# A change to a kernel

A Trainium2 kernel in raw Bass. Each change is traced through the code before it is run; then its result is given, and at the end why.

## The kernel

This version passes the check below. Parts that the changes do not touch are left out, as marked.

~~~python
import concourse.bass as bass
from concourse import mybir
from contextlib import ExitStack
from itertools import count
def gnn_two_layers(nc, A, out):
    fp32, bf16, i32 = mybir.dt.float32, mybir.dt.bfloat16, mybir.dt.int32
    ALU, ACT, AX = mybir.AluOpType, mybir.ActivationFunctionType, mybir.AxisListType
    P = 128
    N, D = A["x"].shape
    E = A["src"].shape[0]
    TY = A["L1_gnn_edge_emb"].shape[0]
    WIN = P - TY
    NT = -(-N // WIN)
    LAST = N - (NT - 1) * WIN
    GN = 4
    NG = NT // GN
# ... lines 17 to 20 left out
    BLK = 32
    FLD = 5
    NB = ER * ROW // BLK
    SG = 4
    RB = P // BLK
    SLOTS = (E + NT * (BLK - 1 + P - 1)) // P
    NGR = -(-SLOTS // SG)
    SLOTS = NGR * SG
    assert NGR % 2 == 1 and NGR % 3 == 2 and NGR <= P
    RC = -(-SLOTS * RB // P)
# ... lines 31 to 43 stand in the diff
        p, n = ap2.shape
        return ap2.rearrange("p (a n) -> p a n", a=1).to_broadcast([p, m, n])
    def bi(ap2, m):
        p, n = ap2.shape
        return ap2.rearrange("p (n a) -> p n a", a=1).to_broadcast([p, n, m])
    def prow(ap1, p):
        return ap1.rearrange("(a n) -> a n", a=1).to_broadcast([p, ap1.shape[0]])
    top = ExitStack()
    with top:
        def sbt(name, shape, dt, ctx=top):
            return ctx.enter_context(nc.sbuf_tensor(name, shape, dt))
        ps = top.enter_context(nc.psum_tensor("ps", [P, 8 * 512], fp32))
        x = sbt("x_sb", [WIN, NT * D], fp32)
        acc = sbt("acc", [P, (NT + 1) * 2 * P], fp32)
        ident = sbt("ident", [P, P], fp32)
        iof = sbt("iof", [P, P], fp32)
        pcol = sbt("pcol", [P, 1], fp32)
        srcs = sbt("srcs", [P, NGR * SG], i32)
        edgef = sbt("edgef", [P, NGR * 4 * SG], fp32)
# ... lines 63 to 73 left out
        rpart = halves[0:TY, 0:3 * D]
        ACW0 = 2 * WIN
        ACW1 = 2 * WIN + TY
        x3 = x[:, :].rearrange("p (t d) -> p t d", t=NT)
# ... lines 78 to 89 stand in the diff
            bpool = s("bpool", [WIN, D], fp32)
            bself = s("bself", [WIN, D], fp32)
# ... lines 92 to 120 left out
            wantf = s("wantf", [NGR, SG * RB], fp32)
            want_i = s("want_i", [NGR, SG * RB], i32)
# ... lines 123 to 130 stand in the diff
            flds3 = flds[0:NGR, :].rearrange("p (f e) -> p f e", f=FLD)
# ... lines 132 to 139 stand in the diff
            sd = s("sd", [WIN, GN], fp32)
            rs = s("rs", [WIN, GN], fp32)
# ... lines 142 to 150 left out
            late_in = sem("late1_in")
            vec_ready = sem("vec_ready")
            vec_taken = sem("vec_taken")
# ... lines 154 to 159 stand in the diff
            io_set = sem("io_set")
            id_set = sem("id_set")
# ... lines 162 to 172 left out
            nat_in = sem("nat_in")
            rows_ready = sem("rows_ready")
            rows_out = sem("rows_out")
# ... lines 176 to 200 left out
            def _(eng):
                eng.wait_ge(pads_set, 1)
                full = (ER - 1) * ROW
                for f, name, off in ((1, "dst", 0), (3, "dst", 1), (0, "src", 0), (2, "edge_type_16", 0)):
                    dst_cols = slice(f * ROW, (f + 1) * ROW)
                    eng.dma_start(nat_i[0:ER - 1, dst_cols],
                                  A[name][off:off + full].rearrange("(p e) -> p e", e=ROW)).then_inc(edges_in, 16)
                    eng.dma_start(nat_i[ER - 1:ER, f * ROW:f * ROW + EL - off],
                                  A[name][off + full:E].rearrange("(p e) -> p e", p=1)).then_inc(edges_in, 16)
# ... lines 210 to 215 stand in the diff
                eng.dma_start(bpool[:, :], prow(A["L0_gnn_b_pool"], WIN)).then_inc(bias_in, 16)
                eng.dma_start(bself[:, :], prow(A["L0_gnn_b_self"], WIN)).then_inc(bias_in, 16)
                eng.dma_start(bneigh[:, :], prow(A["L0_gnn_b_neigh"], WIN)).then_inc(bias_in, 16)
# ... lines 219 to 228 left out
                eng.dma_start(wins[:, :], win_d.rearrange("(a c) -> a c", a=1)).then_inc(want_in, 16)
                eng.wait_ge(recs_in, 16 * RC)
# ... lines 231 to 237 stand in the diff
                first = (SG * RB - 1) * FLD * BLK + last_dst
                with nc.allow_non_contiguous_dma(reason="one element of each group"):
# ... lines 240 to 249 stand in the diff
                eng.wait_ge(edges_in, 160)
                with nc.allow_non_contiguous_dma(reason="vectors of a few hundred elements as columns"):
                    for t, name in ((task, "L1_gnn_task_embedding"), (mab1, "L1_gnn_ma_b1"), (mab2, "L1_gnn_ma_b2"),
                                    (uab1, "L1_gnn_ua_b1"), (uab2, "L1_gnn_ua_b2"), (msgb, "L1_gnn_msg_b")):
                        eng.dma_start(t, A[name].rearrange("(k p) -> p k", p=P)).then_inc(params_in, 16)
# ... lines 255 to 281 left out
                def h0(i):
# ... lines 283 to 286 left out
                    for k in range(GN):
                        ins = eng.activation(h[:, k * D:(k + 1) * D], x[:, bass.ds((i * GN + k) * D, D)], ACT.Relu,
                                             scale=rs[:, k:k + 1], bias=nb[:, k:k + 1])
                    ins.then_inc(h_ready, 1)
                def turn(i):
                    eng.wait_ge(t_ready, i + 1)
                    src = bank(0, 2).rearrange("p (k c) -> p k c", k=GN)[:, :, 0:2 * WIN]
                    eng.activation(hT[:, :].rearrange("p (k c) -> p k c", k=GN), src, ACT.Copy).then_inc(hT_ready, 1)
# ... lines 295 to 309 left out
            def _(eng):
                eng.memset(ident[:, :], 0.0).then_inc(id_set, 1)
                eng.wait_ge(id_set, 1)
                eng.affine_select(out=ident[:, :], in_=ident[:, :], compare_op=ALU.not_equal, fill=1.0,
                                  base=0, pattern=[[-1, P]], channel_multiplier=1).then_inc(id_set, 1)
# ... lines 315 to 339 left out
            def _(eng):
# ... lines 341 to 388 left out
                for f in range(FLD):
                    for k in range(SG):
                        ins = eng.transpose(bank(f)[:, k * NGR:(k + 1) * NGR],
                                            flds[0:NGR, f * GW + k * P:f * GW + (k + 1) * P], ident[0:NGR, 0:NGR])
                    ins.then_inc(cols_ready, 1)
            @block.vector
# ... lines 395 to 400 stand in the diff
                eng.memset(ones[:, :], 1.0)
# ... lines 402 to 434 left out
                eng.scalar_tensor_tensor(out=blk4[:, :, 4, :], in0=be(same[:, :]), scalar=-2 * NPAD, in1=be(nat_f[:, 0:ROW]),
                                         op0=ALU.mult, op1=ALU.add).then_inc(blk_ready, 1)
                for w in range(1, NT + 1):
                    if w > 4:
# ... lines 439 to 445 stand in the diff
                eng.wait_ge(prep, next(step))
                eng.tensor_copy(s_i[:, :], s_f[:, :]).then_inc(starts_read, 1)
                eng.wait_ge(starts_read, 1)
                eng.tensor_scalar(fb_i[:, :], s_i[:, :], BLK.bit_length() - 1, None, ALU.arith_shift_right).then_inc(prep, 1)
# ... lines 450 to 527 left out
                w0b = bi(w0[:, :], P)
# ... lines 529 to 535 stand in the diff
                e4k = e4.rearrange("p (k e) -> p k e", k=SG)
# ... lines 537 to 543 stand in the diff
                    if f == 0:
                        eng.tensor_copy(srcs[:, :].rearrange("p (g k) -> p g k", k=SG), src)
                    else:
                        at = {3: 0, 4: 1, 2: 2, 1: 3}[f]
                        eng.tensor_copy(edgef4[:, :, at, :], src)
        def has(g):
            return not isinstance(g, int) or 0 <= g < NGR
        def wait(eng, sem, n):
            if not isinstance(n, int) or n > 0:
                eng.wait_ge(sem, n)
        def over_groups(eng, step, ring, lag, ahead=0, back=4):
            first = -(-back // ring) * ring
            turns = (NGR - ahead - first) // ring
            for g in range(first):
                step(g, g % ring, g // ring)
            with eng.Fori(0, turns) as i:
                for r in range(ring):
# ... lines 561 to 575 stand in the diff
            regs = [eng.alloc_register(name=f"win{n}_{k}") for k in range(SG)]
            eng.load(regs, wins[0:1, bass.ds(g * SG, SG)])
# ... lines 578 to 607 stand in the diff
            ab1, emb, rsb, rres = (up[0:TY, a:a + D] for a in (1024, 1280, 1536, 1792))
            rres2 = up[0:TY, 2048:2304]
            upb1 = up[0:WIN, 2304:2560]
            params_in = sem2("params2_in")
            rows_in = sem2("rows_in")
            late_in = sem2("late_in")
            tps = sem2("tps")
            tv = sem2("tv")
# ... lines 616 to 668 stand in the diff
                for k in range(2):
                    ins = eng.transpose(bank(0)[:, k * TY:(k + 1) * TY], emb[:, k * P:(k + 1) * P], ident[0:TY, 0:TY])
# ... lines 671 to 692 left out
                eng.wait_ge(tv, T_MC)
                for k in range(2):
                    eng.matmul(bank(5)[0:TY, 0:D], embT[:, k * TY:(k + 1) * TY], mc[:, k * D:(k + 1) * D], start=k == 0, stop=False)
                for jh in range(2):
# ... lines 697 to 736 stand in the diff
                eng.tensor_scalar(gain[:, :], gain[:, :], 0.5, 1.0, ALU.mult, ALU.add).then_inc(done, 1)
                eng.wait_ge(done, next(one))
# ... lines 739 to 767 left out
                eng.wait_ge(done, next(one))
                eng.tensor_copy(rpart[:, 2 * D:3 * D], rres2).then_inc(done, 1)
                eng.wait_ge(tps, 4)
                eng.tensor_tensor(c2[:, :], bank(6)[0:WIN, 0:D], upb1, ALU.add)
# ... lines 772 to 801 stand in the diff
            step(0)
            with eng.Fori(0, NG - 1 - ahead) as i:
# ... lines 804 to 807 left out
        with b3:
            def s(name, shape, dt):
                return sbt(name, shape, dt, b3)
            def sem(name):
                return b3.enter_context(nc.semaphore(name))
# ... lines 813 to 825 left out
            zeros = s("zeros", [P, GN * ACW0], fp32)
            zeroed = sem("zeroed_b")
# ... lines 828 to 833 stand in the diff
            rs_ready = sem("rs_ready_b")
# ... lines 835 to 854 left out
            def _(eng):
                def step(i):
                    if has_tiles(i):
                        to = ph_d[bass.ds(i * (GN * WIN), GN * WIN), :].rearrange("(k p) d -> p k d", p=WIN)
                        eng.wait_ge(h_ready, i + 1)
                        eng.sem_inc(hop_s, 1)
                        eng.dma_start(to[:, :, D:2 * D], h[:, :].rearrange("p (k d) -> p k d", k=GN)).then_inc(h_stored, 16)
# ... lines 862 to 868 stand in the diff
            def _(eng):
# ... lines 870 to 898 left out
            def _(eng):
                def step(i):
                    if has_tiles(i):
# ... lines 902 to 906 left out
                        for k in range(GN):
                            ins = eng.activation(h[:, k * D:(k + 1) * D], x[:, bass.ds((i * GN + k) * D, D)], ACT.Relu,
                                                 scale=rs[:, k:k + 1], bias=nb[:, k:k + 1])
                        ins.then_inc(h_ready, 1)
                    if has_tiles(i - 1):
# ... lines 912 to 927 left out
                        eng.sem_inc(hop_a, 1)
                        eng.activation(up[0:WIN, bass.ds((i - 1) * (GN * D), GN * D)], bank(6, 2)[0:WIN, :], ACT.Copy).then_inc(u_out, 1)
                over_tiles(eng, step)
            @block.gpsimd
# ... lines 932 to 937 stand in the diff
                    eng.sem_inc(hop_p, 1)
                    eng.tensor_copy(nT[:, :], acc[:, bass.ds(i * (GN * ACW0), GN * ACW0)]).then_inc(nt_ready, 1)
                    eng.wait_ge(nt_ready, i + 1)
                    eng.sem_inc(hop_p, 1)
                    eng.tensor_copy(acc[:, bass.ds(i * (GN * ACW0), GN * ACW0)], zeros[:, :])
# ... lines 943 to 983 left out
        with b4:
            RING = 6
            def ring4(name, shape, dt, n=RING):
                return [sbt(f"{name}{r}", shape, dt, b4) for r in range(n)]
            def sem4(name):
                return b4.enter_context(nc.semaphore(name))
            gath = [attw] + ring4("gath1_", [P, SG * 2 * D], fp32, RING - 1)
            curi = ring4("curi1_", [P, SG], i32)
# ... lines 992 to 998 left out
            cur_ready = sem4("cur_ready1")
            got = [sem4(f"got1_{r}") for r in range(RING)]
# ... lines 1001 to 1017 left out
                def step(g, r, n):
                    wait(eng, hot_ready, g - 1)
                    key_r = key[r % 2]
                    eng.dma_start(key_r[0:WIN, :], prow(node_row_d[bass.ds(g * GW, GW)], WIN)).then_inc(key_in[r % 2], 16)
                    eng.dma_start(key_r[WIN:P, :], prow(type_row_d[bass.ds(g * GW, GW)], TY)).then_inc(key_in[r % 2], 16)
# ... lines 1023 to 1025 left out
                def step(g, r, n):
                    eng.wait_ge(cur_ready, g + 1)
                    wait(eng, sums_ready, g - 5)
                    eng.sem_inc(hop_p, 1)
                    for k in range(SG):
                        eng.indirect_dma_start(gath[r][:, k * 2 * D:(k + 1) * 2 * D], None, ph_d[:, :],
                                               bass.IndirectOffsetOnAxis(ap=curi[r][:, k:k + 1], axis=0)).then_inc(got[r], 16)
# ... lines 1033 to 1137 left out
        with b5:
            def s(name, shape, dt):
                return sbt(name, shape, dt, b5)
            def sem(name):
                return b5.enter_context(nc.semaphore(name))
# ... lines 1143 to 1217 left out
                def step(i):
                    if has_tiles(i + 1):
                        add_c2(i + 1)
                    eng.wait_ge(h1_in, i * 16 + 16)
                    hg = h1[:, :].rearrange("p (k d) -> p k d", k=GN)
                    eng.tensor_tensor(hg, hg, bc(upb2[:, :], GN), ALU.add).then_inc(hb_ready, 1)
                    xg = x3[:, bass.ds(i * GN, GN), :]
                    eng.tensor_tensor(xg, xg, bc(lnb[:, :], GN), ALU.add).then_inc(xb_ready, 1)
# ... lines 1226 to 1355 left out
def kernel(**inputs):
# ... lines 1357 to 1367 left out
    for i, (shape, dtype) in enumerate(_OUTS):
        dt = _mybir.dt.from_np(_np.dtype(dtype))
        outs.append(nc.dram_tensor(f"out_{i}_dram", shape, dt, kind="ExternalOutput").ap())
# ... lines 1371 to 1373 left out
~~~

## The check

Each version is built for the chip and then run in the instruction-level simulator with its race detector on. The run must end, and the outputs must be finite and agree with the reference within bounds. A version can fail by a data race, a semaphore race, a deadlock, NaN or inf, wrong values, a read of memory that it has not written, or a refusal by the build. The simulator fills memory that was never written with NaN and refuses most reads of bytes that still belong to an earlier tile.

## Change 1, to the kernel above

~~~diff
--- before.py
+++ after.py
@@ -31,13 +31,23 @@
     NPAD = 4000.0
     NEG = 3.0e38
     GW = SG * P
+    CH = -(-E // P)
+    CL = E - (P - 1) * CH
+    BJ = 8
+    NBJ = -(-CH // BJ)
+    HJ = 8
+    NHJ = -(-CH // HJ)
+    GJ = 4
+    NGJ = -(-CH // GJ)
+    assert 0 < CL <= CH
+    hist_d = nc.dram_tensor("hist_d", [P * CH + 1, D], fp32, kind="Internal").ap()
+    link_d = nc.dram_tensor("link_d", [P], fp32, kind="Internal").ap()
     blocks_d = nc.dram_tensor("blocks_d", [NB + 1, FLD * BLK], fp32, kind="Internal").ap()
     want_d = nc.dram_tensor("want_d", [RC * P], i32, kind="Internal").ap()
     rec_d = nc.dram_tensor("rec_d", [RC * P, FLD * BLK], fp32, kind="Internal").ap()
     win_d = nc.dram_tensor("win_d", [SLOTS], i32, kind="Internal").ap()
     node_row_d = nc.dram_tensor("node_row_d", [SLOTS * P], bf16, kind="Internal").ap()
     type_row_d = nc.dram_tensor("type_row_d", [SLOTS * P], bf16, kind="Internal").ap()
-    start_row_d = nc.dram_tensor("start_row_d", [SLOTS * P], bf16, kind="Internal").ap()
     hp_d = nc.dram_tensor("hp_d", [NT * WIN, D], fp32, kind="Internal").ap()
     ph_d = nc.dram_tensor("ph_d", [NT * WIN, 2 * D], fp32, kind="Internal").ap()
     def bc(ap2, m):
@@ -78,12 +88,27 @@
         edgef4 = edgef[:, :].rearrange("p (g f k) -> p g f k", g=NGR, f=4)
         def bank(b, n=1):
             return ps[:, b * 512:(b + n) * 512]
+        mc = sbt("mc", [P, 2 * D], fp32)
+        em = sbt("em", [TY, D], fp32)
+        c2 = sbt("c2", [WIN, D], fp32)
+        upw2 = sbt("upw2", [P, 2 * D], fp32)
+        w2b = sbt("w2b", [P, D], fp32)
+        b2c = sbt("b2c", [P, 1], fp32)
+        esc = sbt("esc", [P, 1], fp32)
+        chains = ExitStack()
+        chain_src = sbt("chain_src", [P, CH], i32, chains)
+        chain_dst = sbt("chain_dst", [P, CH], i32, chains)
+        chain_w = sbt("chain_w", [P, CH], fp32, chains)
+        chain_next = sbt("chain_next", [P, 1], i32, chains)
+        chain_prev = sbt("chain_prev", [P, 1], i32, chains)
+        first_sems = []
         b1 = ExitStack()
         with b1:
             def s(name, shape, dt):
                 return sbt(name, shape, dt, b1)
             def sem(name):
-                return b1.enter_context(nc.semaphore(name))
+                first_sems.append(nc.alloc_semaphore(name))
+                return first_sems[-1]
             wraw = s("wraw", [P, 3 * 2 * D], fp32)
             wpT = s("wpT", [P, 2 * D], fp32)
             wsT = s("wsT", [P, 2 * D], fp32)
@@ -123,8 +148,8 @@
             want_pad = s("want_pad", [1, RC * P - SLOTS * RB], i32)
             want = s("want", [P, RC], i32)
             recs = s("recs", [P, RC * FLD * BLK], fp32)
-            nat = s("nat", [NGR, SG * RB * FLD * BLK], fp32)
-            nat4 = nat[:, :].rearrange("p (b f e) -> p b f e", f=FLD, e=BLK)
+            nat = acc[0:NGR, 0:SG * RB * FLD * BLK]
+            nat4 = nat.rearrange("p (b f e) -> p b f e", f=FLD, e=BLK)
             prev = s("prev", [NGR, 1], fp32)
             dsts = s("dsts", [NGR, GW + 1], fp32)
             flds = s("flds", [P, FLD * GW], fp32)
@@ -132,8 +157,6 @@
             junk = flds[:, 0:4 * ROW]
             row_n = s("row_n", [NGR, GW], bf16)
             row_t = s("row_t", [NGR, GW], bf16)
-            row_s = s("row_s", [NGR, GW], bf16)
-            eqp = s("eqp", [NGR, GW], fp32)
             st = s("st", [WIN, GN * 6], fp32)
             mv = s("mv", [WIN, GN * 2], fp32)
             ve = s("ve", [WIN, GN], fp32)
@@ -154,6 +177,7 @@
             pads_set = sem("pads_set")
             x_pad = sem("x_pad")
             edges_in = sem("edges_in")
+            chain_in = sem("chain_in")
             x_in = sem("x_in")
             w_in = sem("w_in")
             bias_in = sem("bias_in")
@@ -210,6 +234,15 @@
                 w1 = A["edge_weight1"].rearrange("e o -> (e o)")
                 eng.dma_start(nat_w[0:ER - 1, :], w1[0:full].rearrange("(p e) -> p e", e=ROW)).then_inc(edges_in, 16)
                 eng.dma_start(nat_w[ER - 1:ER, 0:EL], w1[full:E].rearrange("(p e) -> p e", p=1)).then_inc(edges_in, 16)
+                most = (P - 1) * CH
+                for t, a in ((chain_src, A["src"]), (chain_dst, A["dst"]), (chain_w, w1)):
+                    eng.dma_start(t[0:P - 1, :], a[0:most].rearrange("(p e) -> p e", e=CH)).then_inc(chain_in, 16)
+                    eng.dma_start(t[P - 1:P, 0:CL], a[most:E].rearrange("(p e) -> p e", p=1)).then_inc(chain_in, 16)
+                rows_of = A["dst"][0:most].rearrange("(p e) -> p e", e=CH)
+                with nc.allow_non_contiguous_dma(reason="one element of each run"):
+                    eng.dma_start(chain_next[0:P - 2, :], rows_of[1:P - 1, 0:1]).then_inc(chain_in, 16)
+                    eng.dma_start(chain_next[P - 2:P - 1, :], A["dst"][most:most + 1].rearrange("(p e) -> p e", e=1)).then_inc(chain_in, 16)
+                    eng.dma_start(chain_prev[1:P, :], rows_of[:, CH - 1:CH]).then_inc(chain_in, 16)
                 for n, name in enumerate(("L0_gnn_W_pool", "L0_gnn_W_self", "L0_gnn_W_neigh")):
                     eng.dma_start(wraw[:, n * 2 * D:(n + 1) * 2 * D].rearrange("p (o i) -> p o i", o=2),
                                   A[name].rearrange("(o p) i -> p o i", p=P)).then_inc(w_in, 16)
@@ -231,7 +264,7 @@
                 eng.dma_start(rec_d.rearrange("(c p) f -> p c f", p=P),
                               recs[:, :].rearrange("p (c f) -> p c f", c=RC)).then_inc(recs_out, 16)
                 eng.wait_ge(recs_out, 16)
-                eng.dma_start(nat[:, :], rec_d[0:SLOTS * RB, :].rearrange("(g b) f -> g (b f)", g=NGR)).then_inc(nat_in, 16)
+                eng.dma_start(nat, rec_d[0:SLOTS * RB, :].rearrange("(g b) f -> g (b f)", g=NGR)).then_inc(nat_in, 16)
                 last_dst = 1 * BLK + BLK - 1
                 per = SG * RB * FLD * BLK
                 flat = rec_d.rearrange("r f -> (r f)")
@@ -240,10 +273,11 @@
                     eng.dma_start(prev[1:NGR, :],
                                   flat[0:(NGR - 1) * per].rearrange("(g c) -> g c", c=per)[:, first:first + 1])\
                        .then_inc(nat_in, 16)
-                eng.wait_ge(rows_ready, 3)
-                for d, t in ((node_row_d, row_n), (type_row_d, row_t), (start_row_d, row_s)):
+                eng.wait_ge(rows_ready, 2)
+                for d, t in ((node_row_d, row_n), (type_row_d, row_t)):
                     eng.dma_start(d.rearrange("(g e) -> g e", g=NGR), t[:, :]).then_inc(rows_out, 16)
-                eng.wait_ge(rows_out, 48)
+                eng.wait_ge(rows_out, 32)
+                eng.wait_ge(chain_in, 144)
             @block.scalar
             def _(eng):
                 eng.wait_ge(x_pad, 1)
@@ -395,6 +429,11 @@
             def _(eng):
                 eng.memset(nat_i[:, :].rearrange("p (f e) -> p f e", f=4)[:, 0:3:2, :], 0)
                 eng.memset(nat_i[:, :].rearrange("p (f e) -> p f e", f=4)[:, 1:4:2, :], int(NPAD))
+                eng.memset(chain_src[:, :], 0)
+                eng.memset(chain_dst[:, :], int(NPAD))
+                eng.memset(chain_w[:, :], 0.0)
+                eng.memset(chain_next[:, :], int(NPAD))
+                eng.memset(chain_prev[:, :], -1)
                 eng.memset(nat_w[:, :], 0.0).then_inc(pads_set, 1)
                 eng.memset(x[:, (NT - 1) * D:NT * D], 0.0).then_inc(x_pad, 1)
                 eng.memset(cnt[:, :], 0.0)
@@ -439,7 +478,6 @@
                         eng.wait_ge(cnt_ready, w - 4)
                     eng.tensor_scalar(junk[0:ER, w % 4 * ROW:(w % 4 + 1) * ROW], nat_f[:, 0:ROW], float(w * WIN), 0.0,
                                       ALU.is_lt, ALU.add, accum_out=cnt[:, w:w + 1]).then_inc(cnt_ready, 1)
-                eng.memset(acc[:, :], 0.0)
                 eng.wait_ge(starts_ready, 1)
                 eng.wait_ge(cnt_ready, NT)
                 eng.tensor_copy(s_f[:, :], bank(3)[0:NGR, 0:NT + 1]).then_inc(prep, 1)
@@ -529,7 +567,6 @@
                 eng.wait_ge(prep, next(step))
                 eng.tensor_tensor(flds3[:, 1, :].rearrange("p (k e) -> p k e", k=SG),
                                   dsts[:, 1:GW + 1].rearrange("p (k e) -> p k e", k=SG), w0b, ALU.subtract)
-                eng.tensor_tensor(eqp[:, :], dsts[:, 1:GW + 1], dsts[:, 0:GW], ALU.is_equal)
                 e4 = flds3[:, 4, :]
                 eng.tensor_copy(e4.rearrange("p (b e) -> p b e", e=BLK), nat4[:, :, 4, :]).then_inc(prep, 1)
                 eng.wait_ge(prep, next(step))
@@ -537,7 +574,6 @@
                 eng.tensor_tensor(e4k, e4k, w0b, ALU.subtract).then_inc(flds_ready, 1)
                 eng.tensor_copy(row_n[:, :], flds3[:, 1, :]).then_inc(rows_ready, 1)
                 eng.tensor_copy(row_t[:, :], flds3[:, 2, :]).then_inc(rows_ready, 1)
-                eng.tensor_scalar(row_s[:, :], eqp[:, :], -1.0, NEG, ALU.add, ALU.mult).then_inc(rows_ready, 1)
                 for f in range(FLD):
                     eng.wait_ge(cols_ready, f + 1)
                     src = bank(f)[:, 0:SG * NGR].rearrange("p (k g) -> p g k", k=SG)
@@ -561,15 +597,6 @@
                     step(i * ring + (first + r), r, i + first // ring)
             for g in range(first + turns * ring, NGR + lag):
                 step(g, g % ring, g // ring)
-        qw = sbt("qw", [P, (NT + 1) * 3 * D], bf16)
-        qw3 = qw[:, :].rearrange("p (w c) -> p w c", w=NT + 1)
-        mc = sbt("mc", [P, 2 * D], fp32)
-        em = sbt("em", [TY, D], fp32)
-        c2 = sbt("c2", [WIN, D], fp32)
-        upw2 = sbt("upw2", [P, 2 * D], fp32)
-        w2b = sbt("w2b", [P, D], fp32)
-        b2c = sbt("b2c", [P, 1], fp32)
-        esc = sbt("esc", [P, 1], fp32)
         load_no = count()
         def windows(eng, g):
             n = next(load_no)
@@ -578,30 +605,70 @@
             return [eng.snap(r, donate=True, min_val=0, max_val=NT) for r in regs]
         b2 = ExitStack()
         with b2:
-            def s2(name, shape, dt):
-                return [sbt(f"{name}{r}", shape, dt, b2) for r in range(2)]
+            def s(name, shape, dt):
+                return sbt(name, shape, dt, b2)
+            def s2(name, shape, dt, n=2):
+                return [sbt(f"{name}{r}", shape, dt, b2) for r in range(n)]
             def sem2(name):
                 return b2.enter_context(nc.semaphore(name))
-            gath = s2("gath", [P, SG * D], fp32)
-            curi = s2("curi", [P, SG], i32)
-            gw = s2("gw", [P, SG * D], fp32)
-            mask = s2("mask", [P, GW], bf16)
-            scan = s2("scan", [P, 2 * GW], fp32)
-            rowm = s2("rowm", [P, SG * D], fp32)
-            ends = s2("ends", [P, SG * WIN], fp32)
-            cur_ready = sem2("cur_ready")
-            got = [sem2(f"got{r}") for r in range(2)]
-            mask_in = [sem2(f"mask_in{r}") for r in range(2)]
+            RINGG = 6
+            RINGH = 2
+            own = s("own", [P, CH], fp32)
+            low = s("low", [P, CH], fp32)
+            quo = s("quo", [P, CH], fp32)
+            tail = s("tail", [P, CH], fp32)
+            smask = s("smask", [P, CH], fp32)
+            node_b = s("node_b", [P, CH], bf16)
+            win_b = s("win_b", [P, CH], bf16)
+            place_i = s("place_i", [P, CH], i32)
+            part_i = s("part_i", [P, CH], i32)
+            off = s("off", [P, CH], fp32)
+            hi_b = s("hi_b", [P, CH], bf16)
+            lo_b = s("lo_b", [P, CH], bf16)
+            iob = s("iob", [P, P], bf16)
+            edge = s("edge", [P, 16], fp32)
+            gath = s2("gath", [P, GJ * D], fp32, RINGG)
+            hist = s2("hist", [P, HJ * D], fp32, RINGH)
+            first_state = s("first_state", [P, D], fp32)
+            zrow = s("zrow", [1, D], fp32)
+            node_hot = s2("node_hot", [P, BJ * WIN], bf16)
+            win_hot = s2("win_hot", [P, BJ * NT], bf16)
+            win_pos = s2("win_pos", [P, BJ * 2 * NT], bf16)
+            end_f = s("end_f", [WIN, NT], fp32)
+            end_z = s("end_z", [WIN, NT], fp32)
+            end_i = s("end_i", [WIN, NT], i32)
+            keep = s("keep", [WIN, NT], fp32)
+            tied_b = s("tied_b", [P, WIN], fp32)
+            tied_w = s("tied_w", [P, NT], fp32)
+            tied = s("tied", [P, NT * WIN], fp32)
+            link = s("link", [P, P], fp32)
+            run = s("run", [P, 2 * (P + 1)], fp32)
+            carry = s("carry", [P, D], fp32)
+            ngb = [gath[r][0:WIN, :] for r in range(2)]
+            prep2 = sem2("prep2")
+            io_set2 = sem2("io_set2")
+            got = [sem2(f"got{r}") for r in range(RINGG)]
             gw_ready = sem2("gw_ready")
+            stepped = sem2("stepped")
+            saved = [sem2(f"saved{r}") for r in range(RINGH)]
+            hot_made = sem2("hot_made")
+            hot_used = sem2("hot_used")
+            ends_in = sem2("ends_in")
+            ends_out = sem2("ends_out")
+            tied_ready = sem2("tied_ready")
+            tied_in = sem2("tied_in")
+            link_set = sem2("link_set")
+            link_out = sem2("link_out")
+            link_in = sem2("link_in")
             turned = sem2("turned")
-            scanned = sem2("scanned")
+            ran = sem2("ran")
             unturned = sem2("unturned")
-            rows_back = sem2("rows_back")
-            ends_ready = sem2("ends_ready")
-            selected = sem2("selected")
-            summed = sem2("summed")
-            hop_p2 = sem2("hop_p2")
-            hop_a2 = sem2("hop_a2")
+            carried = sem2("carried")
+            ngot = [sem2(f"ngot{r}") for r in range(2)]
+            chosen = sem2("chosen")
+            merged = sem2("merged")
+            n_turned = sem2("n_turned")
+            n_put = sem2("n_put")
             v3 = sbt("v3", [P, 2], fp32, b2)
             c1 = sbt("c1", [P, 2], fp32, b2)
             vw, ubB, taskB, c1B, embT = (up[:, a:b] for a, b in ((0, 512), (512, 736), (736, 768), (768, 800), (800, 832)))
@@ -616,53 +683,69 @@
             done = sem2("done_b")
             T_TASK, T_EMB, T_VW, T_MC = range(1, 5)
             block = b2.enter_context(nc.Block())
+            def state_at(j):
+                return hist[j // HJ % RINGH][:, j % HJ * D:(j % HJ + 1) * D]
+            def row_at(j):
+                return gath[j // GJ % RINGG][:, j % GJ * D:(j % GJ + 1) * D]
+            def in_batch(q):
+                return min(BJ, CH - q * BJ)
             @block.sync
             def _(eng):
                 eng.dma_start(emb, A["L1_gnn_edge_emb"]).then_inc(params_in, 16)
                 eng.dma_start(ab1, prow(A["L1_gnn_att_b1"], TY)).then_inc(rows_in, 16)
                 eng.dma_start(upb1, prow(A["L1_gnn_up_b1"], WIN)).then_inc(rows_in, 16)
-                def step(g, r, n):
-                    wait(eng, scanned, (g - 1) * 2)
-                    eng.dma_start(mask[r][:, :], prow(start_row_d[bass.ds(g * GW, GW)], P)).then_inc(mask_in[r], 16)
-                over_groups(eng, step, 2, 0, back=6)
                 eng.dma_start(upw2[:, :].rearrange("p (k n) -> p k n", n=D),
                               A["L1_gnn_up_W2"].rearrange("(k p) n -> p k n", p=P)).then_inc(late_in, 16)
                 eng.dma_start(w2b[:, :], prow(A["L1_gnn_att_W2"].rearrange("d o -> (d o)"), P)).then_inc(late_in, 16)
                 eng.dma_start(b2c[:, :], prow(A["L1_gnn_att_b2"], P)).then_inc(late_in, 16)
                 eng.dma_start(esc[:, :], prow(A["L1_gnn_edge_scale"], P)).then_inc(late_in, 16)
-                eng.wait_ge(done, 10)
-                eng.dma_start(qw3[WIN:P, :, :], bc(rpart, NT + 1)).then_inc(late_in, 16)
-                eng.wait_ge(late_in, 80)
+                eng.wait_ge(link_set, 1)
+                eng.dma_start(link_d.rearrange("(p o) -> p o", o=1), edge[:, 6:7]).then_inc(link_out, 16)
+                eng.dma_start(hist_d[P * CH:P * CH + 1, :], zrow[:, :]).then_inc(link_out, 16)
+                eng.wait_ge(link_out, 32)
+                eng.dma_start(link[:, :], prow(link_d, P)).then_inc(link_in, 16)
+                for q in range(NHJ):
+                    j0, j1 = q * HJ, min(CH, (q + 1) * HJ)
+                    eng.wait_ge(stepped, j1)
+                    eng.dma_start(hist_d[0:P * CH, :].rearrange("(p j) f -> p (j f)", p=P)[:, j0 * D:j1 * D],
+                                  hist[q % RINGH][:, 0:(j1 - j0) * D]).then_inc(saved[q % RINGH], 16)
+                eng.wait_ge(late_in, 64)
             @block.gpsimd
             def _(eng):
-                def step(g, r, n):
-                    eng.wait_ge(cur_ready, g + 1)
-                    wait(eng, gw_ready, g - 1)
-                    eng.sem_inc(hop_p2, 1)
-                    for k in range(SG):
-                        eng.indirect_dma_start(gath[r][:, k * D:(k + 1) * D], None, hp_d[:, :],
-                                               bass.IndirectOffsetOnAxis(ap=curi[r][:, k:k + 1], axis=0)).then_inc(got[r], 16)
-                over_groups(eng, step, 2, 0, back=6)
+                numbers = sorted(old.num for old in first_sems)
+                assert numbers == list(range(numbers[0], numbers[-1] + 1))
+                eng.sem_clear(range(numbers[0], numbers[-1] + 1))
+                eng.iota(place_i[:, :], [[1, CH]], base=1, channel_multiplier=CH).then_inc(io_set2, 1)
+                for q in range(NGJ):
+                    if q >= RINGG:
+                        eng.wait_ge(stepped, (q - RINGG + 1) * GJ)
+                    for j in range(q * GJ, min(CH, (q + 1) * GJ)):
+                        eng.indirect_dma_start(row_at(j), None, hp_d[:, :],
+                                               bass.IndirectOffsetOnAxis(ap=chain_src[:, j:j + 1], axis=0)).then_inc(got[q % RINGG], 16)
+                for r in range(RINGH):
+                    eng.wait_ge(saved[r], 16 * len(range(r, NHJ, RINGH)))
+                eng.wait_ge(link_out, 32)
+                eng.wait_ge(ends_out, 1)
+                for i in range(NG):
+                    if i >= 2:
+                        eng.wait_ge(n_turned, i - 1)
+                    for k in range(GN):
+                        t = i * GN + k
+                        eng.indirect_dma_start(ngb[i % 2][:, k * D:(k + 1) * D], None, hist_d[:, :],
+                                               bass.IndirectOffsetOnAxis(ap=end_i[:, t:t + 1], axis=0)).then_inc(ngot[i % 2], 16)
             @block.scalar
             def _(eng):
-                for r in range(2):
-                    eng.activation(curi[r][:, :], srcs[:, r * SG:(r + 1) * SG], ACT.Copy).then_inc(cur_ready, 1)
-                def step(g, r, n):
-                    if has(g):
-                        eng.wait_ge(got[r], (n + 1) * (16 * SG))
-                        wait(eng, turned, g - 1)
-                        eng.sem_inc(hop_a2, 1)
-                        for k in range(SG):
-                            ins = eng.activation(gw[r][:, k * D:(k + 1) * D], gath[r][:, k * D:(k + 1) * D], ACT.Copy,
-                                                 scale=edgef[:, bass.ds(g * (4 * SG) + k, 1)])
-                        ins.then_inc(gw_ready, 1)
-                    if has(g + 2):
-                        eng.activation(curi[r][:, :], srcs[:, bass.ds(g * SG + 2 * SG, SG)], ACT.Copy).then_inc(cur_ready, 1)
-                    if has(g - 2):
-                        wait(eng, selected, g - 3)
-                        eng.wait_ge(unturned, g - 1)
-                        eng.activation(rowm[r][:, :], bank(4, 2), ACT.Copy).then_inc(rows_back, 1)
-                over_groups(eng, step, 2, 2, 2, back=6)
+                for j in range(CH):
+                    q = j // GJ
+                    if j % GJ == 0:
+                        eng.wait_ge(got[q % RINGG], (q // RINGG) * (16 * GJ) + 16 * min(GJ, CH - q * GJ))
+                    eng.activation(row_at(j), row_at(j), ACT.Copy, scale=chain_w[:, j:j + 1]).then_inc(gw_ready, 1)
+                eng.wait_ge(unturned, 1)
+                eng.activation(carry[:, :], bank(5)[:, 0:D], ACT.Copy).then_inc(carried, 1)
+                for i in range(NG):
+                    eng.wait_ge(n_turned, i + 1)
+                    eng.activation(acc[:, i * GN * ACW0:(i + 1) * GN * ACW0].rearrange("p (k c) -> p k c", k=GN),
+                                   bank(4 + 2 * (i % 2), 2).rearrange("p (k c) -> p k c", k=GN)[:, :, 0:ACW0], ACT.Copy).then_inc(n_put, 1)
             @block.tensor
             def _(eng):
                 eng.wait_ge(params_in, 16)
@@ -697,40 +780,65 @@
                     ins = eng.matmul(bank(5)[0:TY, 0:D], c1B[:, jh * TY:(jh + 1) * TY], upw1[:, (2 + jh) * D:(3 + jh) * D],
                                      start=False, stop=jh == 1)
                 ins.then_inc(tps, 1)
-                eng.wait_ge(tv, T_MC + 1)
-                def step(g, r, n):
-                    if has(g):
-                        wait(eng, scanned, (g - 1) * 2)
-                        eng.wait_ge(gw_ready, g + 1)
-                        for k in range(SG):
-                            for hf in range(2):
-                                ins = eng.transpose(bank(2 * r + hf)[:, k * P:(k + 1) * P],
-                                                    gw[r][:, k * D + hf * P:k * D + hf * P + P], ident[:, :])
-                        ins.then_inc(turned, 1)
-                    if has(g - 1):
-                        wait(eng, rows_back, g - 1)
-                        eng.wait_ge(scanned, g * 2)
-                        for k in range(SG):
-                            for hf in range(2):
-                                ins = eng.transpose(bank(4, 2)[:, k * D + hf * P:k * D + hf * P + P],
-                                                    scan[1 - r][:, hf * GW + k * P:hf * GW + (k + 1) * P], ident[:, :])
-                        ins.then_inc(unturned, 1)
-                    if has(g - 3):
-                        eng.wait_ge(ends_ready, g - 2)
-                        eng.wait_ge(rows_back, g - 2)
-                        for k in range(SG):
-                            if k % 2 == 0:
-                                wait(eng, summed, (g - 4) * SG + k + 2 if not isinstance(g, int) or g > 3 else 0)
-                            for hf in range(2):
-                                ins = eng.matmul(bank(6, 2)[:, k * 256 + hf * WIN:k * 256 + (hf + 1) * WIN],
-                                                 rowm[1 - r][:, k * D + hf * P:k * D + hf * P + P],
-                                                 ends[1 - r][:, k * WIN:(k + 1) * WIN], start=True, stop=True)
-                        ins.then_inc(selected, 1)
-                over_groups(eng, step, 2, 3, back=6)
+                for q in range(NBJ):
+                    eng.wait_ge(hot_made, q + 1)
+                    for k in range(in_batch(q)):
+                        j = q * BJ + k
+                        ins = eng.matmul(bank(2)[0:WIN, 0:2 * NT], node_hot[q % 2][:, k * WIN:(k + 1) * WIN],
+                                         win_pos[q % 2][:, k * 2 * NT:(k + 1) * 2 * NT], start=j == 0, stop=j == CH - 1)
+                    ins.then_inc(hot_used, 1)
+                ins = eng.matmul(bank(3)[0:WIN, 0:NT], tied_b[:, :], tied_w[:, :], start=True, stop=True)
+                ins.then_inc(ends_in, 1)
+                eng.wait_ge(stepped, CH)
+                for hf in range(2):
+                    ins = eng.transpose(bank(4)[:, hf * P:(hf + 1) * P], state_at(CH - 1)[:, hf * P:(hf + 1) * P], ident[:, :])
+                ins.then_inc(turned, 1)
+                eng.wait_ge(ran, 2)
+                for hf in range(2):
+                    ins = eng.transpose(bank(5)[:, hf * P:(hf + 1) * P], run[:, hf * (P + 1):hf * (P + 1) + P], ident[:, :])
+                ins.then_inc(unturned, 1)
+                eng.wait_ge(carried, 1)
+                def choose(i):
+                    if i >= 2:
+                        eng.wait_ge(merged, i - 1)
+                    for k in range(GN):
+                        t = i * GN + k
+                        ins = eng.matmul(bank(2 * (i % 2), 2)[0:WIN, k * D:(k + 1) * D], tied[:, t * WIN:(t + 1) * WIN], carry[:, :],
+                                         start=True, stop=True)
+                    ins.then_inc(chosen, 1)
+                def turn(i):
+                    eng.wait_ge(merged, i + 1)
+                    if i >= 2:
+                        eng.wait_ge(n_put, i - 1)
+                    for k in range(GN):
+                        for hf in range(2):
+                            ins = eng.transpose(bank(4 + 2 * (i % 2), 2)[:, k * 256 + hf * WIN:k * 256 + (hf + 1) * WIN],
+                                                ngb[i % 2][:, k * D + hf * P:k * D + hf * P + P], ident[0:WIN, 0:WIN])
+                    ins.then_inc(n_turned, 1)
+                eng.wait_ge(ends_out, 1)
+                choose(0)
+                for i in range(NG):
+                    if i + 1 < NG:
+                        choose(i + 1)
+                    turn(i)
             @block.vector
             def _(eng):
+                step = count(1)
+                def after(ins):
+                    ins.then_inc(prep2, 1)
+                    eng.wait_ge(prep2, next(step))
+                eng.memset(zrow[:, :], 0.0)
+                eng.memset(run[:, :], 0.0)
+                eng.memset(first_state[:, :], 0.0)
+                eng.tensor_copy(iob[:, :], iof[:, :])
+                eng.tensor_copy(edge[:, 0:1], chain_prev[:, :])
+                eng.tensor_copy(edge[:, 1:2], chain_next[:, :])
+                after(eng.tensor_copy(own[:, :], chain_dst[:, :]))
+                eng.memset(smask[:, 0:1], -NEG)
+                eng.tensor_tensor(tail[:, 0:CH - 1], own[:, 0:CH - 1], own[:, 1:CH], ALU.not_equal)
+                after(eng.tensor_tensor(tail[:, CH - 1:CH], own[:, CH - 1:CH], edge[:, 1:2], ALU.not_equal))
+                after(eng.tensor_scalar(smask[:, 1:CH], tail[:, 0:CH - 1], -NEG, None, ALU.mult))
                 one = count(1)
-                eng.memset(qw[:, NT * 3 * D:(NT + 1) * 3 * D], 0.0)
                 for k in range(2):
                     ins = eng.tensor_copy(taskB[:, k * TY:(k + 1) * TY], task[:, k:k + 1].to_broadcast([P, TY]))
                 ins.then_inc(tv, 1)
@@ -772,30 +880,106 @@
                 eng.tensor_copy(mc[:, :], bank(7)).then_inc(tv, 1)
                 eng.wait_ge(tps, 5)
                 eng.tensor_copy(em[:, :], bank(5)[0:TY, 0:D]).then_inc(tv, 1)
-                def step(g, r, n):
-                    if has(g - 4):
-                        w = windows(eng, g - 4)
-                        eng.wait_ge(selected, g - 3)
-                    for k in range(SG):
-                        if has(g - 4):
-                            to = acc[:, bass.ds(w[k] * ACW0, ACW0)]
-                            wait(eng, summed, (g - 4) * SG + k)
-                            eng.tensor_tensor(to, bank(6, 2)[:, k * 256:k * 256 + ACW0], to, ALU.add).then_inc(summed, 1)
-                        if has(g - 2):
-                            ins = eng.tensor_scalar(ends[r][:, k * WIN:(k + 1) * WIN], iof[:, 0:WIN],
-                                                    edgef[:, bass.ds((g - 2) * (4 * SG) + SG + k, 1)], None, ALU.is_equal)
-                    if has(g - 2):
-                        ins.then_inc(ends_ready, 1)
-                    if has(g):
-                        eng.wait_ge(mask_in[r], (n + 1) * 16)
-                        wait(eng, unturned, g - 1)
-                        wait(eng, scanned, g * 2)
-                        eng.wait_ge(turned, g + 1)
-                        for hf in range(2):
-                            start = 0.0 if isinstance(g, int) and g == 0 else scan[1 - r][:, (hf + 1) * GW - 1:(hf + 1) * GW]
-                            eng.tensor_tensor_scan(scan[r][:, hf * GW:(hf + 1) * GW], mask[r][:, :], bank(2 * r + hf),
-                                                   start, ALU.add, ALU.max).then_inc(scanned, 1)
-                over_groups(eng, step, 2, 4, back=6)
+                def chain(j):
+                    if j % HJ == 0 and j // HJ >= RINGH:
+                        q = j // HJ
+                        eng.wait_ge(saved[q % RINGH], 16 * (q // RINGH))
+                    if j > 0:
+                        eng.wait_ge(stepped, j)
+                    eng.wait_ge(gw_ready, j + 1)
+                    eng.scalar_tensor_tensor(out=state_at(j), in0=state_at(j - 1) if j else first_state[:, :],
+                                             scalar=smask[:, j:j + 1], in1=row_at(j), op0=ALU.add, op1=ALU.max).then_inc(stepped, 1)
+                def split_nodes():
+                    after(eng.tensor_scalar(quo[:, :], own[:, :], 1.0 / WIN, 0.5 / WIN - 0.5, ALU.mult, ALU.add))
+                    after(eng.tensor_copy(part_i[:, :], quo[:, :]))
+                    after(eng.tensor_copy(quo[:, :], part_i[:, :]))
+                    after(eng.scalar_tensor_tensor(out=low[:, :], in0=quo[:, :], scalar=float(-WIN), in1=own[:, :],
+                                                   op0=ALU.mult, op1=ALU.add))
+                    eng.wait_ge(io_set2, 1)
+                    after(eng.tensor_scalar(off[:, :], low[:, :], 0.0, None, ALU.is_lt))
+                    after(eng.tensor_tensor(quo[:, :], quo[:, :], off[:, :], ALU.subtract))
+                    after(eng.tensor_scalar(off[:, :], low[:, :], float(WIN), None, ALU.is_ge))
+                    after(eng.tensor_tensor(quo[:, :], quo[:, :], off[:, :], ALU.add))
+                    after(eng.scalar_tensor_tensor(out=low[:, :], in0=quo[:, :], scalar=float(-WIN), in1=own[:, :],
+                                                   op0=ALU.mult, op1=ALU.add))
+                    eng.tensor_copy(node_b[:, :], low[:, :])
+                    eng.tensor_copy(edge[:, 9:10], quo[:, 0:1])
+                    after(eng.tensor_scalar(part_i[:, :], place_i[:, :], 8, None, ALU.arith_shift_right))
+                    eng.tensor_copy(hi_b[:, :], part_i[:, :])
+                    after(eng.scalar_tensor_tensor(out=lo_b[:, :], in0=part_i[:, :], scalar=-256.0, in1=place_i[:, :],
+                                                   op0=ALU.mult, op1=ALU.add))
+                    after(eng.scalar_tensor_tensor(out=quo[:, :], in0=quo[:, :], scalar=1.0, in1=tail[:, :], op0=ALU.add, op1=ALU.mult))
+                    after(eng.tensor_scalar(win_b[:, :], quo[:, :], -1.0, None, ALU.add))
+                def links():
+                    eng.tensor_tensor(edge[:, 2:3], own[:, 0:1], edge[:, 0:1], ALU.is_equal)
+                    eng.tensor_tensor(edge[:, 3:4], own[:, 0:1], own[:, CH - 1:CH], ALU.is_equal)
+                    after(eng.tensor_scalar(edge[:, 4:5], tail[:, CH - 1:CH], -1.0, 1.0, ALU.mult, ALU.add))
+                    eng.tensor_tensor(edge[:, 5:6], edge[:, 2:3], edge[:, 3:4], ALU.mult)
+                    after(eng.tensor_tensor(edge[:, 7:8], edge[:, 3:4], edge[:, 4:5], ALU.mult))
+                    eng.tensor_scalar(edge[:, 6:7], edge[:, 5:6], -1.0, NEG, ALU.add, ALU.mult).then_inc(link_set, 1)
+                    after(eng.tensor_scalar(edge[:, 7:8], edge[:, 7:8], -1.0, 1.0, ALU.mult, ALU.add))
+                    after(eng.tensor_tensor(edge[:, 8:9], edge[:, 7:8], edge[:, 2:3], ALU.mult))
+                def tie():
+                    first = slice(0, 1)
+                    eng.tensor_scalar(tied_b[:, :], iof[:, 0:WIN], low[:, first], None, ALU.is_equal)
+                    eng.tensor_scalar(tied_w[:, :], iof[:, 0:NT], edge[:, 9:10], edge[:, 8:9], ALU.is_equal, ALU.mult).then_inc(tied_ready, 1)
+                    eng.wait_ge(tied_ready, 1)
+                    for t in range(NT):
+                        ins = eng.tensor_scalar(tied[:, t * WIN:(t + 1) * WIN], tied_b[:, :], tied_w[:, t:t + 1], None, ALU.mult)
+                    ins.then_inc(tied_ready, 1)
+                def batch(q):
+                    n, r = in_batch(q), q % 2
+                    if q >= 2:
+                        eng.wait_ge(hot_used, q - 1)
+                    jj = slice(q * BJ, q * BJ + n)
+                    eng.tensor_tensor(node_hot[r][:, 0:n * WIN].rearrange("p (k c) -> p k c", k=n), bc(iob[:, 0:WIN], n),
+                                      bi(node_b[:, jj], WIN), ALU.is_equal)
+                    w3 = win_hot[r][:, 0:n * NT].rearrange("p (k c) -> p k c", k=n)
+                    after(eng.tensor_tensor(w3, bc(iob[:, 0:NT], n), bi(win_b[:, jj], NT), ALU.is_equal))
+                    wp = win_pos[r][:, 0:n * 2 * NT].rearrange("p (k h c) -> p k h c", k=n, h=2)
+                    eng.tensor_tensor(wp[:, :, 0, :], w3, bi(hi_b[:, jj], NT), ALU.mult)
+                    eng.tensor_tensor(wp[:, :, 1, :], w3, bi(lo_b[:, jj], NT), ALU.mult).then_inc(hot_made, 1)
+                def ends():
+                    eng.wait_ge(ends_in, 1)
+                    after(eng.tensor_scalar(end_f[:, :], bank(2)[0:WIN, 0:NT], 256.0, None, ALU.mult))
+                    eng.tensor_scalar(keep[:, :], bank(3)[0:WIN, 0:NT], -1.0, NEG, ALU.add, ALU.mult)
+                    after(eng.tensor_tensor(end_f[:, :], bank(2)[0:WIN, NT:2 * NT], end_f[:, :], ALU.add))
+                    after(eng.tensor_scalar(end_z[:, :], end_f[:, :], 0.0, float(P * CH + 1), ALU.is_equal, ALU.mult))
+                    after(eng.scalar_tensor_tensor(out=end_f[:, :], in0=end_f[:, :], scalar=-1.0, in1=end_z[:, :],
+                                                   op0=ALU.add, op1=ALU.add))
+                    eng.tensor_copy(end_i[:, :], end_f[:, :]).then_inc(ends_out, 1)
+                links()
+                for j in range(CH):
+                    chain(j)
+                    if j == 3:
+                        split_nodes()
+                    if j == 5:
+                        tie()
+                    if j >= 8 and j % 4 == 0 and (j - 8) // 4 < NBJ:
+                        batch((j - 8) // 4)
+                    if j == 8 + 4 * NBJ:
+                        ends()
+                eng.wait_ge(link_in, 16)
+                eng.wait_ge(turned, 1)
+                for hf in range(2):
+                    o = hf * (P + 1)
+                    eng.tensor_tensor_scan(run[:, o + 1:o + P + 1], link[:, :], bank(4)[:, hf * P:(hf + 1) * P], -NEG,
+                                           ALU.add, ALU.max).then_inc(ran, 1)
+                for i in range(NG):
+                    eng.wait_ge(ngot[i % 2], (i // 2 + 1) * (16 * GN))
+                    eng.wait_ge(chosen, i + 1)
+                    for k in range(GN):
+                        t = i * GN + k
+                        nk = ngb[i % 2][:, k * D:(k + 1) * D]
+                        ins = eng.scalar_tensor_tensor(out=nk, in0=bank(2 * (i % 2), 2)[0:WIN, k * D:(k + 1) * D],
+                                                       scalar=keep[:, t:t + 1], in1=nk, op0=ALU.add, op1=ALU.max)
+                    ins.then_inc(merged, 1)
+                eng.wait_ge(tied_ready, 2)
+            for old in first_sems:
+                nc.release_semaphore(old)
+        chains.close()
+        qw = sbt("qw", [P, (NT + 1) * 3 * D], bf16)
+        qw3 = qw[:, :].rearrange("p (w c) -> p w c", w=NT + 1)
         def has_tiles(i):
             return not isinstance(i, int) or 0 <= i < NG
         def over_tiles(eng, step, lag=1, ahead=0):
@@ -828,6 +1012,7 @@
             nt_ready = sem("nt_ready")
             n_ready = sem("n_ready")
             x1_ready = sem("x1_ready")
+            types_in = sem("types_in")
             bn = sem("bn_b")
             var_ready = sem("var_ready_b")
             sd_ready = sem("sd_ready_b")
@@ -862,7 +1047,9 @@
                         eng.wait_ge(p_out, i + 1)
                         eng.sem_inc(hop_s, 1)
                         eng.dma_start(to[:, :, 0:D], pb[:, :].rearrange("p (k d) -> p k d", k=GN)).then_inc(p_stored, 16)
+                eng.dma_start(qw3[WIN:P, :, :], bc(rpart, NT + 1)).then_inc(types_in, 16)
                 over_tiles(eng, step, 0)
+                eng.wait_ge(types_in, 16)
                 eng.wait_ge(h_stored, 16 * NG)
                 eng.wait_ge(p_stored, 16 * NG)
             @block.tensor
@@ -932,6 +1119,7 @@
             def _(eng):
                 eng.memset(zeros[:, :], 0.0)
                 eng.memset(acc[:, NT * ACW0:(NT + 1) * ACW1], 0.0).then_inc(zeroed, 1)
+                eng.memset(qw[0:WIN, NT * 3 * D:(NT + 1) * 3 * D], 0.0)
                 eng.wait_ge(zeroed, 1)
                 def step(i):
                     wait(eng, n_ready, i)
~~~

### Trace

1. The hunks in order.
- Setup: CH, CL, BJ, HJ and GJ; DRAM `hist_d` and `link_d`; `start_row_d` removed.
- Top: `mc`..`esc` allocated earlier; stack `chains` with five buffers; b1 semaphores through `alloc_semaphore`, kept in `first_sems`.
- b1: `nat` becomes a slice of `acc`; `row_s` and `eqp` go; nine chain DMAs on `chain_in`; `rows_ready` 3→2, `rows_out` 48→32; memsets of the chain buffers; `memset(acc)` removed; `qw` no longer allocated before b2.
- b2: masks, scans and window sums replaced by a per-column chain, history stores, one-hot end positions, a carry over partitions, a gather and a merge into `acc`. Then b1's semaphores are released and `qw` is allocated.
- b3: DMA of `rpart` into `qw3[WIN:P]` on `types_in`; gpsimd memset of qw's last window.

2. Sizes. `ubB` is 224 columns and `taskB` 32, so WIN=112, TY=16, D=256. N and E are not printed, so NT and CH stay symbolic. `nat` needs 4·4·5·32=2560 columns of `acc`'s (NT+1)·256, so NT≥9. A total cannot be formed; b2 loses qw's (NT+1)·1536 bytes beside its old tiles and gets 24 KiB of `gath`, 16 KiB of `hist`, `tied` of NT·448 bytes and about a dozen CH-wide rows.

3. Chain loads. Three arrays × 2 DMAs plus 3 edge DMAs make 9·16=144, the value waited for. Can a load precede its memset? The sync queue waits `pads_set`, incremented by the `nat_w` memset issued after all five on VectorE, which is strict FIFO. `chain_next[0:126]` takes rows 1..126, row 126 takes `dst[most]`, row 127 keeps 4000. `chain_prev[1:128]` takes the last columns of rows 0..126; row 0 keeps -1. All rows are written.

4. `nat` in `acc`. Does the removed zeroing leave bytes unwritten? For i in 0..NG-1 ScalarE writes `acc[:, i*GN*ACW0:(i+1)*GN*ACW0]` on 128 partitions, so columns 0..NT·224. The rest up to `(NT+1)*ACW1` is zeroed by the b3 memset. Closed. The nat DMA was ordered with the removed memset by nothing the printed code needs now.

5. Semaphores kept from b1. `sem_clear` runs first on gpsimd in b2's block, after b1's block. Does any b2 line wait on one? Names there come from `sem2`. The contiguity assert depends on the allocator; b1 allocates only these in sequence in the printed lines. A pending b1 DMA increment would matter, but the added `chain_in` and `rows_out` waits end theirs. b2 adds about 45 names to b1's.

6. Gathers. q<6 have no wait. q=6 waits `stepped>=4`: slot 0 held rows 0..3, read by chain steps 0..3. ScalarE waits `got[q%6]` at (q//6)·64+64, or less for the last partial batch, which is the full total each time. It scales in place and increments `gw_ready`; `chain(j)` waits j+1. The next round in a slot is issued only after `stepped`, so no increments mix.

7. History. Vector enters q=2 after `saved[0]>=16`, q=3 after `saved[1]>=16`, q=4 after `saved[0]>=32`. Sync stores q after `stepped>=j1`. Sync first waits `link_set`, which `links()` raises before `chain(0)`, so no cycle. `state_at(j-1)` at a boundary lies in the other slot. The last state is never overwritten.

8. Same-engine reads on VectorE. The DRAIN does not make read-after-write safe, as the Trainium skill's VectorE page says, so each needs a wait. Masks: `tail`, then `after`, then `smask`, then `after`. `links()`: columns 2 and 3 precede the awaited column 4; column 5 precedes the awaited 7; column 6 reads 5 after that. `split_nodes` awaits every dependent step; `hi_b` and `node_b` are followed by later awaited instructions. `chain` waits `stepped>=j`. In `batch`, `w3` is awaited before both products. `tie` waits `tied_ready`. No gap.

9. Values of the end positions. The rounded quotient is corrected by one either way, so either conversion gives the window. Place is 1+p·CH+j; hi is place>>8, lo below 256, both exact in bf16 while E stays under 65536. Pads: own=4000 equals its successor, last compares with `chain_next`=4000, so tail=0 and `win_b`=-1 matches no window. A node with no edge gives 0, becoming -1+P·CH+1=P·CH, the zero row stored from `zrow`. Others give p·CH+j, matching the `(p j)` layout.

10. The carry. `run[p+1]=max(run[p]+link[p], last[p])`; link is 0 only where the whole partition continues the previous node. The first step adds -3e38 to -3e38, overflowing to -inf inside the scan; does it escape? The max with a finite last state gives a finite value, and `run[:,0]` is 0 from the memset. Transposed columns 0..127 give the carry into p. Column 8 marks the one partition where a tied run ends, so bank 3 holds 0 or 1; `keep` is -3e38 or 0. The 0·carry products stay finite. Merge is the right maximum.

11. PSUM. Bank 2 accumulates 2·NT columns from `start=j==0`, with nothing else there; bank 3 takes `tied_b`, made at j=5, before `hot_made`. `ends()` reads both after `ends_in`; `choose(0)` writes banks 0-1 only after `ends_out`. Bank 4 is read by the scans before `merged` 1; bank 5 is released by `carried`. choose(2) waits merged≥1, turn(2) waits n_put≥1; the last trips follow the same offsets. Each operation reads one PSUM tensor.

12. Ordering of `ends()`. It runs at j=8+4·NBJ, about CH/2+8, which must be below CH; a CH of a few hundred satisfies it. PE has by then received all batches, and batch q waits `hot_used` q-1, which PE gives without needing the chain. No cycle.

13. Final gather. `ngb` aliases gath 0 and 1. Are old rows still read? Both `saved` totals imply `stepped>=CH`. The zero row is covered by `link_out>=32`. From i=2, `n_turned>=i-1` frees the slot; `ngot` waits 64, 64, 128. Sound.

14. b3. qw's last window: memset on 0:WIN, DMA on WIN:P for all NT+1, disjoint partitions, `types_in` waited. `rpart` is a view of `halves`; whether b3 rewrites `halves` stands in left-out lines, so nothing is concluded.

15. Weighing. No printed line yields a fault. The riskiest new access is the gather into `ngb` over gath 0/1 from freshly stored `hist_d`, closed by `eng.wait_ge(saved[r], 16 * len(range(r, NHJ, RINGH)))`. Residual risks are the contiguity assert, unseen users of `halves`, and space. The forecast is a pass.

Verdict before the run: it passes the check (chance of passing: 76 in 100).

### Result

The version passed the check. It also gave the right result on a Trainium2 chip.

## Why change 1 passed

A near version failed with a semaphore race:

~~~text
SemaphoreRace: SP (I-771) increments semaphore 131:params2_in from 0 to 16 but is not ordered after Pool (I-767), which cleared it: on hardware the increment may land before that and be discarded.
~~~

From that version to this one:

~~~diff
--- before.py
+++ after.py
@@ -583,5 +583,4 @@
                         at = {3: 0, 4: 1, 2: 2, 1: 3}[f]
                         eng.tensor_copy(edgef4[:, :, at, :], src)
-        nc.clear_and_free_semaphores(first_sems)
         def has(g):
             return not isinstance(g, int) or 0 <= g < NGR
@@ -714,4 +713,7 @@
             @block.gpsimd
             def _(eng):
+                numbers = sorted(old.num for old in first_sems)
+                assert numbers == list(range(numbers[0], numbers[-1] + 1))
+                eng.sem_clear(range(numbers[0], numbers[-1] + 1))
                 eng.iota(place_i[:, :], [[1, CH]], base=1, channel_multiplier=CH).then_inc(io_set2, 1)
                 for q in range(NGJ):
@@ -974,4 +976,6 @@
                     ins.then_inc(merged, 1)
                 eng.wait_ge(tied_ready, 2)
+            for old in first_sems:
+                nc.release_semaphore(old)
         chains.close()
         qw = sbt("qw", [P, (NT + 1) * 3 * D], bf16)
~~~

The weak place is the reuse of b1's semaphore numbers. In the near version `nc.clear_and_free_semaphores(first_sems)` stood between the two blocks, so b2's names could take numbers that Pool was still clearing. The message shows this on 131: Pool (I-767) clears it and SP (I-771) increments it as `params2_in` from 0 to 16, with nothing ordering the two. SP's first DMA in b2, `eng.dma_start(emb, ...)`, is likely that increment.

Here b1's semaphores stay allocated through b2, because `nc.release_semaphore(old)` comes only after the block's code. `params2_in` and the other b2 names therefore get other numbers. `eng.sem_clear(range(numbers[0], numbers[-1] + 1))` runs on Pool and touches only b1's numbers, which no printed b2 line increments or awaits. The contiguity assert keeps foreign numbers out of the range.

A later block can reuse the numbers only once b2's block is over. That its end orders the clear before them is inferred from the clean run.

The deciding rule comes from the message: an increment that comes after the clear of the same semaphore must be ordered after that clear, or on hardware it may land before it and be discarded. Before the clear, b1's new DMAs are drained by `eng.wait_ge(chain_in, 144)`.

The trace in hindsight. The forecast was right, but the place the near version broke was only half closed. Step 5 asked "Does any b2 line wait on one?" and relied on names; it never asked whether b2's semaphores could share the cleared numbers, nor named the late release that prevents it. Its "b2 adds about 45 names" is false: the printed `sem2` calls make 37. Its "added `chain_in` and `rows_out` waits" is half false: the `rows_out` wait already existed and went from 48 to 32.

Steps 4, 6 to 10 and 13 hold when recounted. Step 11's "nothing else there" for bank 2 rested partly on left-out tensor lines, and step 12's CH of "a few hundred" was a guess. The result settles the doubts over space, the contiguity assert, and `halves` for this run.

To carry over. When a change clears one block's semaphores and returns their numbers, check that no engine in the next block can increment a reused number before the clear. Look for the numbers staying allocated until the block holding the clear has ended.
